# A change to a kernel

A Trainium2 kernel in raw Bass. Each change is traced through the code before it is run; then its result is given, and at the end why.

## The inputs

From the reference program:

~~~python
kernel_name = 'mk_seq_postln_d2_jaxref_r8_bc95f7'
~~~

The reference program's inputs, by name, type and shape:

~~~text
L0_attn_x: float32 [4, 1024, 128]
L0_attn_w_down_q: float32 [64, 128]
L0_attn_w_down_kv: float32 [64, 128]
L0_attn_w_up_q: float32 [1024, 64]
L0_attn_w_up_k: float32 [1024, 64]
L0_attn_w_up_v: float32 [1024, 64]
L0_attn_w_out: float32 [128, 1024]
L0_attn_ln_scale: float32 [128]
L0_attn_ln_bias: float32 [128]
L0_ffn_gate_weight: float32 [8, 128]
L0_ffn_e_score_correction_bias: float32 [8]
L0_ffn_gate_proj: float32 [8, 64, 128]
L0_ffn_up_proj: float32 [8, 64, 128]
L0_ffn_down_proj: float32 [8, 128, 64]
L1_attn_Wq: float32 [128, 128]
L1_attn_Wk: float32 [128, 128]
L1_attn_Wv: float32 [128, 128]
L1_attn_Wo: float32 [128, 128]
L1_ffn_qweights: int32 [6, 128, 128]
L1_ffn_scales: float32 [6, 128, 8]
L1_ffn_biases: float32 [6, 128]
L1_ffn_lora_a: float32 [6, 32, 128]
L1_ffn_lora_b: float32 [6, 128, 32]
L1_ffn_ln_gamma: float32 [3, 128]
L1_ffn_ln_beta: float32 [3, 128]
~~~

## The kernel

This version passes the check below. Parts that the changes do not touch are left out, as marked.

~~~python
from contextlib import ExitStack
import numpy as np
import concourse.bass as bass
from concourse import mybir
ALU = mybir.AluOpType
ACT = mybir.ActivationFunctionType
AX = mybir.AxisListType
F32 = mybir.dt.float32
F32R = mybir.dt.float32r
I32 = mybir.dt.int32
P = 128
B, S, D = 4, 1024, 128
TT = S // P
QC = 512
NQC = S // QC
CT = QC // P
H, DH = 16, 64
PAIRS = H // 2
NP = B * PAIRS
UNITS = NQC * TT
LN_EPS = 1e-5
SUMS_AT, OUT_AT, ADD_AT, NORM_AT, NORM2 = 1, 5, 8, 1, 0
MAX_SLOTS = [0, 0, 0] * 2 + [1, 1, 2] * 8 + [0] * 18
MAX_BEFORE = lambda slot: sum(MAX_SLOTS[:slot])
TURN_AT, PROJECT_AT, HI_AT = 30, [[31, 32], [35, 36]], (14, 15)
SWAP = [i ^ 1 for i in range(32)]
RSQRT_GUESS = 0x5F3759DF
def rsqrt_on_vector(dve, done, base, value, half, guess):
    dve.tensor_scalar(half.bitcast(I32), value.bitcast(I32), 1, None, ALU.logical_shift_right).then_inc(done, 1)
    dve.wait_ge(done, base + 1)
    dve.tensor_scalar(guess.bitcast(I32), half.bitcast(I32), -1, RSQRT_GUESS, ALU.mult, ALU.add).then_inc(done, 1)
    for k in range(3):
        dve.wait_ge(done, base + 3 * k + 2)
        dve.scalar_tensor_tensor(half, guess, -0.5, guess, ALU.mult, ALU.mult).then_inc(done, 1)
        dve.wait_ge(done, base + 3 * k + 3)
        dve.tensor_tensor(half, half, value, ALU.mult).then_inc(done, 1)
        dve.wait_ge(done, base + 3 * k + 4)
        dve.scalar_tensor_tensor(guess, half, 1.5, guess, ALU.add, ALU.mult).then_inc(done, 1)
    dve.wait_ge(done, base + 11)
RSQRT_STEPS = 11
def semaphores(nc, stage, t):
    made, before = [], t.made_before
    t.made_before = made
    def end():
        for s in made:
            nc.gpsimd.sem_clear(s)
        for s in before:
            nc.release_semaphore(s)
    def sem(name):
        made.append(nc.alloc_semaphore(name))
        return made[-1]
    stage.callback(end)
    return sem
def project_inputs(nc, t, d):
    with ExitStack() as ctx:
        sb = lambda n, s, dt=F32: ctx.enter_context(nc.sbuf_tensor(n, s, dt))
        sem = semaphores(nc, ctx, t)
        x_tm = sb("x_tm", [P, 2, TT, D])
        n_tm = sb("n_tm", [P, 2, TT, D])
        h_fm = sb("h_fm", [P, 2, S])
# ... lines 61 to 69 left out
        ps = ctx.enter_context(nc.psum_tensor("ps_a", [P, 8, QC], F32))
# ... lines 71 to 80 left out
        def _(sp):
            for dst, src in ((t.ident[:], d.ident), (wd[:], d.wd), (lnp[:], d.lnp), (wv[:], d.wv), (wo[:], d.wo)):
                sp.dma_start(dst, src).then_inc(weights_in, 16)
            for b in range(B):
                if b >= 2:
                    sp.wait_ge(x_turned, 2 * (b - 1))
                    sp.wait_ge(norm_done, TT * (b - 1))
                sp.dma_start(x_tm[:, b % 2], d.x[b * S:(b + 1) * S, :].rearrange("(t p) f -> p t f", p=P)).then_inc(x_in[b % 2], 16)
            for dst, src in ((t.cos[:], d.cos), (t.sin[:], d.sin)):
                sp.dma_start(dst, src).then_inc(tables_in, 16)
            sp.wait_ge(tables_in, 16 * 2)
# ... lines 92 to 116 left out
        def _(act):
            act.wait_ge(weights_in, 16 * 5)
            for b in range(B):
                for c in range(NQC):
                    at = slice(b * S + c * QC, b * S + (c + 1) * QC)
                    act.wait_ge(x_turned, NQC * b + c + 1)
                    act.mul(t.y_fm[:, at], ps[:, c], 2.0).then_inc(x_copied, 1)
                for c in range(NQC):
                    act.wait_ge(n_turned, NQC * b + c + 1)
# ... lines 126 to 129 left out
                for c in range(NQC):
                    at = slice(b * S + c * QC, b * S + (c + 1) * QC)
                    act.wait_ge(c_done, NQC * b + c + 1)
                    act.copy(t.c_fm[:, at], ps[:, 5 + c]).then_inc(c_copied, 1)
        @block.tensor
        def _(pe):
# ... lines 136 to 171 left out
def latent_attention(nc, t, d):
    with ExitStack() as ctx:
        sb = lambda n, s, dt=F32: ctx.enter_context(nc.sbuf_tensor(n, s, dt))
# ... lines 175 to 177 left out
        q_lo_shift = [[sb(f"q_lo_shift{p}{h}", [P, S], F32R) for h in range(2)] for p in range(2)]
        k_hi_one = [[sb(f"k_hi_one{p}{h}", [P, S], F32R) for h in range(2)] for p in range(2)]
        rot = [sb(f"rot{h}", [P, S]) for h in range(2)]
        swapped = [sb(f"swapped{h}", [P, S]) for h in range(2)]
        probs = [sb(f"probs{i}", [P, 2, QC]) for i in range(4)]
        prob_sum = [sb(f"prob_sum{i}", [P, 2, QC]) for i in range(2)]
        wqk = [sb(f"wqk{i}", [P, 2, P]) for i in range(2)]
        v_now = [sb(f"v_now{i}", [P, TT, DH]) for i in range(2)]
        g_now = [sb(f"g_now{i}", [P, D]) for i in range(2)]
        ones = sb("ones", [P, DH])
        o_raw = sb("o_raw", [P, QC])
        recip = sb("recip", [P, QC])
        o_norm = sb("o_norm", [P, QC])
        maxima = sb("maxima", [P, NQC, 2 * TT])
        shift_tm = sb("shift_tm", [P, 2 * TT])
        shift_fm = sb("shift_fm", [2 * TT, P], F32R)
        ps_s = ctx.enter_context(nc.psum_tensor("ps_s", [P, 2, 2, QC], F32))
        ps_p = ctx.enter_context(nc.psum_tensor("ps_p", [P, S], F32))
        ps_o = ctx.enter_context(nc.psum_tensor("ps_o", [P, QC], F32))
        ps_x = ctx.enter_context(nc.psum_tensor("ps_x", [P, QC], F32))
        const_set = sem("b_const_set")
        wqk_in, vg_in = sem("b_wqk_in"), sem("b_vg_in")
        hi_done, lo_done = sem("b_hi_done"), sem("b_lo_done")
        hi_placed = [sem(f"b_hi_placed{h}") for h in range(2)]
        rest_placed = [sem(f"b_rest_placed{h}") for h in range(2)]
        shift_in = sem("b_shift_in")
        prep_full, prep_read = ([sem(f"b_{n}{c}") for c in range(NQC)] for n in ("prep_full", "prep_read"))
        shift_turned = sem("b_shift_turned")
        sin_done, cos_done, rot_done = sem("b_sin"), sem("b_cos"), sem("b_rot")
        max_done, shift_ready = sem("b_max_done"), sem("b_shift_ready")
        qk_done, exp_done, pv_done, added = sem("b_qk_done"), sem("b_exp_done"), sem("b_pv_done"), sem("b_added")
        o_copied, sum_done, recip_done, norm_done = sem("b_o_copied"), sem("b_sum_done"), sem("b_recip_done"), sem("b_norm_done")
        out_done, y_added = sem("b_out_done"), sem("b_y_added")
        block = ctx.enter_context(nc.Block())
        USES = 2 * TT + 2
        def use(m, r):
            return 2 + USES * (m + 1) + r
        def schedule(emit_step, make_loop):
            where = lambda m: ((m // PAIRS) % B, m % PAIRS)
            emit_step(-1, 1, where, False, True)
            emit_step(0, 0, where, False, True)
            with make_loop(0, (NP - 2) // 2) as i:
                for k in (1, 2):
                    def at(m_minus_n, i=i, k=k):
                        j = k + m_minus_n
                        half = i + j // 2
                        return (half // (PAIRS // 2)) % B, (half % (PAIRS // 2)) * 2 + j % 2
                    emit_step(2 * i + k, k % 2, at, True, True)
            emit_step(NP - 1, (NP - 1) % 2, where, True, False)
        def locate(n, at, m_minus_n):
            return at(n + m_minus_n) if isinstance(n, int) else at(m_minus_n)
        @block.sync
        def _(sp):
            sp.dma_start(wqk[0][:], d.wqk[0]).then_inc(wqk_in, 16)
            sp.wait_ge(wqk_in, 16)
            sp.dma_start(wqk[1][:], d.wqk[1]).then_inc(wqk_in, 16)
            sp.wait_ge(const_set, 9)
            def step(n, p, at, attend, prepare):
                if not prepare:
                    return
                nxt = 1 - p
                hi, lo = ([x[:].bitcast(F32) for x in xs] for xs in (swapped, rot))
                for h in range(2):
                    sp.wait_ge(lo_done, 2 * (n + 1) + h + 1)
                    if h == 0 and not (isinstance(n, int) and n < 1):
                        sp.wait_ge(qk_done, UNITS * n)
                    q2, k2 = q_hi_twice[nxt][h][:].bitcast(F32), k_hi_lo[nxt][h][:].bitcast(F32)
                    for dst, src in ((q2[0:DH], hi[h][0:DH]), (q2[DH:P], hi[h][0:DH]),
                                     (k2[0:DH], hi[h][DH:P]), (k2[DH:P], lo[h][DH:P])):
                        sp.dma_start(dst, src).then_inc(hi_placed[h], 16)
                for h in range(2):
                    for dst, src in ((q_lo_shift[nxt][h], lo[h][0:DH]), (k_hi_one[nxt][h], hi[h][DH:P])):
                        sp.dma_start(dst[0:DH].bitcast(F32), src).then_inc(rest_placed[h], 16)
                b1, pair1 = locate(n, at, 1)
                if not (isinstance(n, int) and n < 1):
                    sp.wait_ge(out_done, 2 * n)
                sp.dma_start(v_now[nxt][:], t.v_tm[:, bass.ds(b1 * TT, TT), :]).then_inc(vg_in, 16)
                sp.dma_start(g_now[nxt][:], t.g_all[:, bass.ds(pair1, 1), :].rearrange("p a o -> p (a o)")).then_inc(vg_in, 16)
                sp.wait_ge(shift_ready, n + 2)
                for h in range(2):
                    sp.dma_start(q_lo_shift[nxt][h][DH:DH + 1, :].bitcast(F32).rearrange("o (t q) -> o t q", t=TT),
                                 shift_fm[h * TT:(h + 1) * TT, :].bitcast(F32)).then_inc(shift_in, 16)
                _, pair = locate(n, at, 3)
                sp.wait_ge(wqk_in, 16 * (n + 3))
                sp.dma_start(wqk[nxt][:], d.wqk[bass.ds(pair, 1)].rearrange("a p h f -> p (a h) f")).then_inc(wqk_in, 16)
# ... lines 263 to 266 left out
        def _(pool):
            for p in range(2):
                for h in range(2):
                    pool.memset(q_lo_shift[p][h][DH:P, :].bitcast(F32), 0.0)
                    pool.memset(k_hi_one[p][h][DH:P, :].bitcast(F32), 0.0).then_inc(const_set, 1)
            def step(n, p, at, attend, prepare):
                if isinstance(n, int) and n < 0:
                    return
                for c in range(NQC):
                    for k in range(1, TT):
                        u = c * TT + k
                        pool.wait_ge(exp_done, UNITS * n + u + 1)
                        if k == 1:
                            if not (isinstance(n, int) and n == 0):
                                pool.wait_ge(sum_done, 2 * n + c - 1)
                        else:
                            pool.wait_ge(added, 7 * (2 * n + c) + k - 1)
                        first = probs[(u - 1) % 4] if k == 1 else prob_sum[c]
                        pool.tensor_tensor(prob_sum[c][:], first[:], probs[u % 4][:], ALU.add).then_inc(added, 1)
            schedule(step, pool.Fori)
        @block.scalar
        def _(act):
            def step(n, p, at, attend, prepare):
                zero = isinstance(n, int) and n == 0
                if isinstance(n, int) and n < 0:
                    for h in range(2):
                        hi(n + 2, h)
                    return
                for u in range(UNITS + (not prepare) * 2):
                    if u < UNITS:
                        act.wait_ge(qk_done, UNITS * n + u + 1)
                        if not (zero and u < 4):
                            act.wait_ge(pv_done, UNITS * n + u - 3)
                            c, k = divmod((u - 4) % UNITS, TT)
                            if u >= 4:
                                act.wait_ge(added, 7 * (2 * n + c) + max(k, 1))
                            else:
                                act.wait_ge(added, 7 * (2 * n - 2 + c) + k)
                        act.activation(probs[u % 4][:], ps_s[:, u % 2], ACT.Exp, scale=DH ** -0.5).then_inc(exp_done, 1)
                    if u == 1 and not zero:
                        copy_o(2 * n - 1)
                    if u == 9:
                        copy_o(2 * n)
                    if u == UNITS + 1:
                        copy_o(2 * n + 1)
                    if prepare and u in HI_AT:
                        hi(n + 2, HI_AT.index(u))
            def hi(m, h):
                act.wait_ge(rot_done, 2 * m + h + 1)
                act.copy(swapped[h][:].bitcast(F32R), rot[h][:]).then_inc(hi_done, 1)
            def copy_o(c):
                act.wait_ge(pv_done, TT * (c + 1))
                if not (isinstance(c, int) and c == 0):
                    act.wait_ge(norm_done, c)
                act.copy(o_raw[:], ps_o[:]).then_inc(o_copied, 1)
# ... lines 322 to 325 left out
        def _(dve):
            dve.memset(ones[:], 1.0).then_inc(const_set, 1)
            for p in range(2):
                for h in range(2):
                    dve.wait_ge(const_set, 5)
                    dve.memset(k_hi_one[p][h][DH:DH + 1, :].bitcast(F32), -1.0).then_inc(const_set, 1)
            def rope(m, base, h):
                done = 2 * m + h
                if not (isinstance(m, int) and m == 0):
                    dve.wait_ge(hi_placed[h], 64 * m)
                    dve.wait_ge(rest_placed[h], 32 * m)
                for c in range(NQC):
                    half = slice(c * QC, (c + 1) * QC)
                    dve.wait_ge(prep_full[c], base + h + 1)
                    dve.tensor_tensor(rot[h][:, half], ps_p[:, half], t.cos[:, half], ALU.mult).then_inc(cos_done, 1)
                    dve.stream_shuffle(swapped[h][:, half], ps_p[:, half], SWAP).then_inc(prep_read[c], 1)
                for c in range(NQC):
                    dve.wait_ge(prep_read[c], base + h + 1)
                dve.tensor_tensor(swapped[h][:], swapped[h][:], t.sin[:], ALU.mult).then_inc(sin_done, 1)
                dve.wait_ge(sin_done, done + 1)
                dve.wait_ge(cos_done, NQC * (done + 1))
                dve.tensor_tensor(rot[h][:], rot[h][:], swapped[h][:], ALU.add).then_inc(rot_done, 1)
            def lo(m, h):
                dve.wait_ge(hi_done, 2 * m + h + 1)
                dve.tensor_tensor(rot[h][:].bitcast(F32R), rot[h][:], swapped[h][:], ALU.subtract).then_inc(lo_done, 1)
            def normalise(c):
                dve.wait_ge(sum_done, c + 1)
                dve.reciprocal(recip[:], ps_x[:]).then_inc(recip_done, 1)
                dve.wait_ge(recip_done, c + 1)
                dve.wait_ge(o_copied, c + 1)
                if not (isinstance(c, int) and c == 0):
                    dve.wait_ge(out_done, c)
                dve.tensor_tensor(o_norm[:], o_raw[:], recip[:], ALU.mult).then_inc(norm_done, 1)
            def add_y(c, batch, half):
                dve.wait_ge(out_done, c + 1)
                if not (isinstance(c, int) and c == 0):
                    dve.wait_ge(y_added, c)
                at = t.y_fm[:, bass.ds(batch * S + half * QC, QC)]
                dve.tensor_tensor(at, at, ps_x[:], ALU.add).then_inc(y_added, 1)
            def step(n, p, at, attend, prepare):
                past = not (isinstance(n, int) and n < 1)
                nxt = 1 - p
                now = not (isinstance(n, int) and n < 0)
                for j in range(2 * TT):
                    if prepare:
                        if j == 0 and now:
                            dve.wait_ge(max_done, n + 1)
                        for c in range(NQC):
                            dve.wait_ge(prep_full[c], use(n, j) + 1)
                            dve.tensor_reduce(maxima[:, c, j:j + 1], ps_p[:, c * QC:(c + 1) * QC],
                                              AX.X, ALU.max).then_inc(prep_read[c], 1)
                    if j == NORM_AT and past:
                        normalise(2 * n - 1)
                    if j == ADD_AT and past:
                        add_y(2 * n - 1, locate(n, at, -1)[0], 1)
                if prepare:
                    for c in range(NQC):
                        dve.wait_ge(prep_read[c], use(n, 2 * TT))
                    if now:
                        dve.wait_ge(shift_turned, n + 1)
                    dve.tensor_tensor(shift_tm[:], maxima[:, 0], maxima[:, 1], ALU.max).then_inc(max_done, 1)
                    dve.wait_ge(shift_turned, n + 2)
                    if now:
                        dve.wait_ge(shift_in, 32 * (n + 1))
                    dve.tensor_copy(shift_fm[:], ps_p[0:2 * TT, 0:P]).then_inc(shift_ready, 1)
                if now and NORM2 == 0:
                    normalise(2 * n)
                if prepare:
                    rope(n + 2, use(n, 2 * TT), 0)
                if now and NORM2 == 1:
                    normalise(2 * n)
                if now:
                    add_y(2 * n, locate(n, at, 0)[0], 0)
                if prepare:
                    rope(n + 2, use(n, 2 * TT), 1)
                    for h in range(2):
                        lo(n + 2, h)
                if not prepare:
                    normalise(2 * n + 1)
                    add_y(2 * n + 1, locate(n, at, 0)[0], 1)
            for h in range(2):
                rope(0, 0, h)
            for h in range(2):
                lo(0, h)
            schedule(step, dve.Fori)
        @block.tensor
        def _(pe):
            pe.wait_ge(const_set, 9)
            def project(m, par, batch, base, h, c):
                if h == 0 and c == 0:
                    pe.wait_ge(wqk_in, 16 * (m + 1))
                if not (isinstance(base, int) and base + h == 0):
                    pe.wait_ge(prep_read[c], base + h)
                if h == 0 and c == 0 and not (isinstance(m, int) and m < 1):
                    pe.wait_ge(shift_ready, m)
                pe.matmul(ps_p[:, c * QC:(c + 1) * QC], wqk[par][:, h],
                          t.c_fm[:, bass.ds(batch * S + c * QC, QC)], start=True, stop=True).then_inc(prep_full[c], 1)
            def scores(n, p, u, heads):
                c, k = divmod(u, TT)
                if 0 in heads and not (isinstance(n, int) and n == 0 and u < 2):
                    pe.wait_ge(exp_done, UNITS * n + u - 1)
                if u == 0 and 0 in heads:
                    pe.wait_ge(shift_in, 32 * (n + 1))
                for h in heads:
                    if u == 0:
                        pe.wait_ge(rest_placed[h], 32 * (n + 1))
                    q, keys = slice(c * QC, (c + 1) * QC), slice(k * P, (k + 1) * P)
                    pe.matmul(ps_s[:, u % 2, h], k_hi_lo[p][h][:, keys], q_hi_twice[p][h][:, q], start=True, stop=False)
                    last = pe.matmul(ps_s[:, u % 2, h], k_hi_one[p][h][:, keys], q_lo_shift[p][h][:, q], start=False, stop=True)
                if 1 in heads:
                    last.then_inc(qk_done, 1)
            def weigh(n, p, u):
                c, k = divmod(u, TT)
                pe.wait_ge(exp_done, UNITS * n + u + 1)
                if k == 0:
                    if u == 0:
                        pe.wait_ge(vg_in, 32 * (n + 1))
                    if not (isinstance(n, int) and n == 0 and c == 0):
                        pe.wait_ge(o_copied, 2 * n + c)
                for h in range(2):
                    last = pe.matmul(ps_o[h * DH:(h + 1) * DH, :], v_now[p][:, k], probs[u % 4][:, h],
                                     start=(k == 0), stop=(k == TT - 1))
                last.then_inc(pv_done, 1)
            def sums(c, half):
                pe.wait_ge(added, 7 * (c + 1))
                if not (isinstance(c, int) and c == 0):
                    pe.wait_ge(y_added, c)
                for h in range(2):
                    last = pe.matmul(ps_x[h * DH:(h + 1) * DH, :], ones[:], prob_sum[half][:, h], start=True, stop=True)
                last.then_inc(sum_done, 1)
            def project_out(c, par):
                pe.wait_ge(norm_done, c + 1)
                pe.matmul(ps_x[:], g_now[par][:], o_norm[:], start=True, stop=True).then_inc(out_done, 1)
            def maximum(n, nxt, j, c):
                h, k = divmod(j, TT)
                if k == 0 and c == 0:
                    pe.wait_ge(hi_placed[h], 64 * (n + 2))
                pe.wait_ge(prep_read[c], use(n, j))
                pe.matmul(ps_p[:, c * QC:(c + 1) * QC], q_hi_twice[nxt][h][:, k * P:(k + 1) * P],
                          k_hi_lo[nxt][h][:, c * QC:(c + 1) * QC], start=True, stop=True).then_inc(prep_full[c], 1)
            def turn_shift(n):
                pe.wait_ge(max_done, n + 2)
                pe.transpose(ps_p[0:2 * TT, 0:P], shift_tm[:], t.ident[:]).then_inc(shift_turned, 1)
            def step(n, p, at, attend, prepare):
                nxt = 1 - p
                past = not (isinstance(n, int) and n < 1)
                now = not (isinstance(n, int) and n < 0)
                def prepare_next(slot):
                    for r in range(MAX_BEFORE(slot), MAX_BEFORE(slot + 1)):
                        maximum(n, nxt, r // NQC, r % NQC)
                    if slot == TURN_AT:
                        turn_shift(n)
                    for h in range(2):
                        for c in range(NQC):
                            if slot == PROJECT_AT[h][c]:
                                project(n + 2, p, locate(n, at, 2)[0], use(n, 2 * TT), h, c)
                for u in range(UNITS):
                    for h in range(2):
                        if now:
                            scores(n, p, u, [h])
                        if prepare:
                            prepare_next(3 * u + h)
                    if u == SUMS_AT and past:
                        sums(2 * n - 1, 1)
                    if u == SUMS_AT + 8 and now:
                        sums(2 * n, 0)
                    if now and u >= 2:
                        weigh(n, p, u - 2)
                    elif past:
                        weigh(n - 1, 1 - p, UNITS - 2 + u)
                    if u == OUT_AT and past:
                        project_out(2 * n - 1, 1 - p)
                    if u == OUT_AT + 8 and now:
                        project_out(2 * n, p)
                    if prepare:
                        prepare_next(3 * u + 2)
                if not prepare:
                    weigh(n, p, UNITS - 2)
                    weigh(n, p, UNITS - 1)
                    sums(2 * n + 1, 1)
                    project_out(2 * n + 1, p)
            for h in range(2):
                for c in range(NQC):
                    project(0, 0, 0, 0, h, c)
            schedule(step, pe.Fori)
LN_STEPS = CT + 7 + RSQRT_STEPS
class Bag:
    pass
def norm_buffers(sb, sem, name):
    w = Bag()
    w.stats = sb(f"{name}_stats", [P, CT, 6])
    w.mean, w.gap, w.sq, w.var, w.half, w.rstd = (sb(f"{name}_{x}", [P, CT]) for x in ("mean", "gap", "sq", "var", "half", "rstd"))
    w.chain = sem(f"{name}_chain")
    return w
def layer_norm(dve, w, base, src, dst, done):
    for k in range(CT):
        dve.bn_stats(w.stats[:, k], src(k)).then_inc(w.chain, 1)
    even, odd, even_sq, odd_sq = (w.stats[:, :, j] for j in (1, 4, 2, 5))
    dve.wait_ge(w.chain, base + CT)
    dve.tensor_tensor(w.mean[:], even, odd, ALU.add).then_inc(w.chain, 1)
    dve.tensor_tensor(w.gap[:], even, odd, ALU.subtract).then_inc(w.chain, 1)
    dve.tensor_tensor(w.sq[:], even_sq, odd_sq, ALU.add).then_inc(w.chain, 1)
    dve.wait_ge(w.chain, base + CT + 3)
    dve.tensor_scalar(w.mean[:], w.mean[:], 0.5, None, ALU.mult).then_inc(w.chain, 1)
    dve.scalar_tensor_tensor(w.gap[:], w.gap[:], 0.25, w.gap[:], ALU.mult, ALU.mult).then_inc(w.chain, 1)
    dve.tensor_scalar(w.sq[:], w.sq[:], 1.0 / D, LN_EPS, ALU.mult, ALU.add).then_inc(w.chain, 1)
    dve.wait_ge(w.chain, base + CT + 6)
    dve.tensor_tensor(w.var[:], w.gap[:], w.sq[:], ALU.add).then_inc(w.chain, 1)
# ... lines 534 to 538 left out
NCH = B * S // QC
LANES = 2
E, EI, EP = 8, 64, 4
NG, GS = 4, 2
ROUTE_STEPS = 16
def experts(nc, t, d):
    with ExitStack() as ctx:
        sb = lambda n, s, dt=F32: ctx.enter_context(nc.sbuf_tensor(n, s, dt))
# ... lines 547 to 573 left out
        ps = [ctx.enter_context(nc.psum_tensor(f"ps_c{x}", [P, 4, QC], F32)) for x in lanes]
        each = lambda n: [sem(f"c_{n}{x}") for x in lanes]
        y_in, y_turned, x1_done, x1_turned, x1_ready = map(each, ("y_in", "y_turned", "x1_done", "x1_turned", "x1_ready"))
        logits_done, scores_ready, route, spread_done = map(each, ("logits_done", "scores_ready", "route", "spread_done"))
# ... lines 578 to 583 left out
        ITER = NCH // LANES
        def column(i, x):
            return bass.ds((i * LANES + x) * QC, QC)
# ... lines 587 to 627 left out
        def _(dve):
            dve.wait_ge(weights_in, 16 * 7)
            with dve.Fori(0, ITER) as i:
                for x in lanes:
                    dve.wait_ge(y_turned[x], i + 1)
                    dve.wait_ge(z_done[x], i)
                    tile = lambda k, x=x: ps[x][:, 0, k * P:(k + 1) * P]
                    layer_norm(dve, ln[x], 2 * LN_STEPS * i, tile, lambda k, x=x: x1_tm[x][:, k], x1_done[x])
                for x in lanes:
                    steps = 0
                    def then(ins, x=x):
                        nonlocal steps
                        steps += 1
                        ins.then_inc(route[x], 1)
                        dve.wait_ge(route[x], ROUTE_STEPS * i + steps)
                    def ranks(out, score, n, before, x=x):
                        g, q = (m[x][:, :, 0:n, 0:n] for m in (gt, eq))
                        b = score.unsqueeze(2).broadcast_to([P, CT, n, n])
                        a = score.unsqueeze(3).broadcast_to([P, CT, n, n])
                        then(dve.tensor_tensor(g, b, a, ALU.is_gt))
                        then(dve.tensor_tensor(q, b, a, ALU.is_equal))
                        then(dve.tensor_tensor(q, q, before[:], ALU.mult))
                        then(dve.tensor_tensor(g, g, q, ALU.add))
                        then(dve.tensor_reduce(out[:], g, AX.X, ALU.add))
                    dve.wait_ge(scores_ready[x], i + 1)
                    then(dve.tensor_tensor(choice[x][:], scores[x][:], bias[:], ALU.add))
# ... lines 654 to 659 left out
                    then(dve.scalar_tensor_tensor(weight[x][:], rank[x][:], 2.0, scores[x][:], ALU.is_lt, ALU.mult))
                    then(dve.tensor_reduce(total[x][:], weight[x][:], AX.X, ALU.add))
                    dve.tensor_scalar(total[x][:], total[x][:], 1e-20, None, ALU.add).then_inc(route[x], 1)
                    assert steps == ROUTE_STEPS - 1 + 0, steps
# ... lines 664 to 684 left out
                for x in lanes:
                    dve.wait_ge(z_done[x], i + 1)
                    dve.wait_ge(x2_kept[x], 16 * i)
                    dve.wait_ge(x2_turned[x], i)
                    layer_norm(dve, ln[x], 2 * LN_STEPS * i + LN_STEPS, lambda k, x=x: z_tm[x][:, k],
                               lambda k, x=x: x2_now[x][:, k], x2_done[x])
        @block.tensor
        def _(pe):
            pe.wait_ge(weights_in, 16 * 7)
            with pe.Fori(0, ITER) as i:
                def turn(bank, src, x):
                    for k in range(CT):
                        last = pe.transpose(ps[x][:, bank, k * P:(k + 1) * P], src(k), t.ident[:])
                    return last
                for x in lanes:
                    pe.wait_ge(y_in[x], 16 * (i + 1))
                    pe.wait_ge(z_done[x], i)
                    turn(0, lambda k: y_now[x][:, k * P:(k + 1) * P], x).then_inc(y_turned[x], 1)
                for x in lanes:
                    pe.wait_ge(x1_done[x], CT * (i + 1))
                    pe.wait_ge(x2_copied[x], i)
                    turn(1, lambda k: x1_tm[x][:, k], x).then_inc(x1_turned[x], 1)
                for x in lanes:
                    pe.wait_ge(x1_ready[x], i + 1)
# ... lines 709 to 712 left out
                for e in range(EP):
                    for x in lanes:
# ... lines 715 to 720 left out
                        if e == 0:
                            pe.wait_ge(spread_done[x], i + 1)
                        two = lambda k: spread[x][:, k, 2 * e:2 * e + 2].rearrange("p e r -> p (e r)")
                        turn(3, two, x).then_inc(gate_up_done[x], 1)
                    for x in lanes:
# ... lines 726 to 730 left out
                for x in lanes:
                    pe.wait_ge(x2_done[x], CT * (i + 1))
                    turn(1, lambda k: x2_now[x][:, k], x).then_inc(x2_turned[x], 1)
AH, AD = 16, 8
AG, AR = 4, 4
SLOT = P // AR
Z_EPS = 1e-6
STEPS = [(c, k) for c in range(NQC) for k in range(CT * (c + 1))]
HALVES = 2 * len(STEPS)
def causal(nc, t, d):
    with ExitStack() as ctx:
        sb = lambda n, s, dt=F32: ctx.enter_context(nc.sbuf_tensor(n, s, dt))
# ... lines 743 to 764 left out
        ps_s = [ctx.enter_context(nc.psum_tensor(f"ps_d_s{i}", [P, 2, QC], F32)) for i in range(2)]
        bank = lambda n: ctx.enter_context(nc.psum_tensor(n, [P, QC], F32))
# ... lines 767 to 772 left out
        o_copied, o_turned, z_ready, z_recip, out_done = map(sem, ("d_o_copied", "d_o_turned", "d_z_ready", "d_z_recip", "d_out_done"))
        each = lambda n: [sem(f"d_{n}{c}") for c in range(NQC)]
        y_turned, y_ready, wo_done, sum_done, x3_done, x3_turned, x3_copied, x3_kept = map(
            each, ("y_turned", "y_ready", "wo_done", "sum_done", "x3_done", "x3_turned", "x3_copied", "x3_kept"))
        block = ctx.enter_context(nc.Block())
        PROJ = AG * NQC
        AHEAD = {(0, 2): 0, (1, 1): 1}
        def each_step():
            for g in range(AG):
                for s, (c, k) in enumerate(STEPS):
                    yield g, s, c, k, max(0, (k - CT * c) * P)
        def copy_o(act, b, g, c):
            n = NQC * g + c - 1
            steps = len(STEPS) * (n // NQC) + (CT if n % NQC == 0 else len(STEPS))
            act.wait_ge(pv_done, len(STEPS) * AG * b + steps)
            act.wait_ge(o_turned, PROJ * b + max(n - 1, 0))
            act.copy(o_rows[n % 2][:], ps_o[:]).then_inc(o_copied, 1)
        @block.sync
        def _(sp):
            for dst, src in ((wq, d.wq1), (wk, d.wk1), (wv, d.wv1), (wo, d.wo1), (rows, d.part_rows), (mask, d.causal_mask)):
                sp.dma_start(dst[:], src).then_inc(weights_in, 16)
            with sp.Fori(0, B) as b:
                sp.wait_ge(proj_done, PROJ * b)
                sp.dma_start(x_now[:], t.y_fm[:, bass.ds(b * S, S)]).then_inc(x_in, 16)
                for c in range(NQC):
                    sp.wait_ge(x3_copied[c], b + 1)
                    sp.dma_start(t.y_fm[:, bass.ds(b * S + c * QC, QC)], x3_fm[c][:]).then_inc(x3_kept[c], 16)
            for c in range(NQC):
                sp.wait_ge(x3_kept[c], 16 * B)
        @block.gpsimd
        def _(pool):
            pool.memset(vx[:], 0.0).then_inc(vx_zero, 1)
            for p in range(2):
                for r in range(AR):
                    pool.memset(q_rows[p][r][:].bitcast(F32), 0.0).then_inc(vx_set, 1)
        @block.scalar
        def _(act):
            act.wait_ge(weights_in, 16 * 6)
            act.wait_ge(vx_set, 2 * AR + 2)
            with act.Fori(0, B) as b:
                def split(g, c):
                    n = PROJ * b + NQC * g + c
                    act.wait_ge(proj_done, n + 1)
                    act.wait_ge(rows_done, n)
                    act.copy(q_hi[:], ps_q[:])
                    act.mul(q_part[:], ps_q[:], rows[:, 0:1])
                    act.copy(k_hi[:], ps_k[:])
                    act.mul(k_part[:], ps_k[:], rows[:, 2:3]).then_inc(split_done, 1)
                split(0, 0)
                split(0, 1)
                for g, s, c, k, off in each_step():
                    for r in range(2):
                        half = HALVES * g + 2 * s + r
                        act.wait_ge(qk_done, HALVES * AG * b + half + 1)
                        act.wait_ge(pv_done, len(STEPS) * AG * b + max(len(STEPS) * g + s - 1, 0))
                        act.activation(a[half % 4][:, :, off:], ps_s[r][:, :, off:], ACT.Square, bias=shift[:],
                                       scale=0.25).then_inc(squared, 1)
# ... lines 830 to 843 left out
        def _(dve):
# ... lines 845 to 849 left out
            with dve.Fori(0, B) as b:
                def make_rows(g, c):
                    n = PROJ * b + NQC * g + c
                    at = slice(c * QC, (c + 1) * QC)
                    dve.wait_ge(split_done, n + 1)
                    dve.wait_ge(qk_done, HALVES * AG * b + max(HALVES * (g - 1), 0))
                    for r in range(AR):
                        q = slice(r * SLOT, (r + 1) * SLOT)
                        dve.scalar_tensor_tensor(q_rows[g % 2][r][q, at], q_hi[q, :].bitcast(F32), rows[q, 1:2], q_part[q, :],
                                                 ALU.mult, ALU.add)
                    dve.scalar_tensor_tensor(k_rows[g % 2][:, at], k_hi[:].bitcast(F32), rows[:, 3:4], k_part[:],
                                             ALU.mult, ALU.add).then_inc(rows_done, 1)
                def normalise(n):
                    g, c = divmod(n, NQC)
                    turned = ps_t[:].rearrange("p (k r f) -> p k r f", k=CT, r=AR)
                    dve.wait_ge(o_turned, PROJ * b + n + 1)
                    dve.wait_ge(out_done, PROJ * b + max(n - 1, 0))
                    dve.tensor_scalar(z[n % 2][:], turned[:, :, :, AD], Z_EPS, None, ALU.add).then_inc(z_ready, 1)
                    dve.wait_ge(z_ready, PROJ * b + n + 1)
                    dve.reciprocal(z[n % 2][:], z[n % 2][:]).then_inc(z_recip, 1)
                    dve.wait_ge(z_recip, PROJ * b + n + 1)
                    to = out_tm[:, CT * c:CT * (c + 1), AR * AD * g:AR * AD * (g + 1)]
                    dve.tensor_tensor(to.rearrange("p k (r f) -> p k r f", r=AR), turned[:, :, :, 0:AD],
                                      z[n % 2][:].unsqueeze(3).broadcast_to([P, CT, AR, AD]), ALU.mult).then_inc(out_done, 1)
# ... lines 874 to 880 left out
                for g, s, c, k, off in each_step():
# ... lines 882 to 895 left out
                    if k == 1 and (g or c):
                        normalise(NQC * g + c - 1)
                normalise(PROJ - 1)
                for c in range(NQC):
                    dve.wait_ge(wo_done[c], b + 1)
                    dve.tensor_tensor(z_tm[c][:], sum_bank[c][:].rearrange("p (k f) -> p k f", k=CT),
                                      t.x2_tm[:, bass.ds(b * TT + c * CT, CT), :], ALU.add).then_inc(sum_done[c], 1)
                for c in range(NQC):
                    dve.wait_ge(sum_done[c], b + 1)
                    dve.wait_ge(x3_turned[c], b)
                    layer_norm(dve, ln[c], LN_STEPS * b, lambda k, c=c: z_tm[c][:, k], lambda k, c=c: x3_tm[c][:, k], x3_done[c])
        @block.tensor
        def _(pe):
            pe.wait_ge(weights_in, 16 * 6)
            pe.wait_ge(vx_set, 2 * AR + 2)
            with pe.Fori(0, B) as b:
                def project(g, c):
                    n = PROJ * b + NQC * g + c
                    at = slice(c * QC, (c + 1) * QC)
                    pe.wait_ge(split_done, n)
                    pe.matmul(ps_q[:], wq[:, g], x_now[:, at], start=True, stop=True)
                    pe.matmul(ps_k[:], wk[:, g], x_now[:, at], start=True, stop=True).then_inc(proj_done, 1)
                def scores(g, s, c, k, off):
                    for r in range(2):
                        half = HALVES * g + 2 * s + r
                        pe.wait_ge(squared, HALVES * AG * b + max(half - 1, 0))
                        for h in range(2):
                            last = pe.matmul(ps_s[r][:, h, off:], k_rows[g % 2][:, k * P:(k + 1) * P],
                                             q_rows[g % 2][2 * r + h][:, c * QC + off:(c + 1) * QC], start=True, stop=True)
                        last.then_inc(qk_done, 1)
                def weigh(g, s, c, k, off):
                    pe.wait_ge(a_ready, HALVES * AG * b + HALVES * g + 2 * s + 2)
                    if k == 0:
                        pe.wait_ge(o_copied, PROJ * b + NQC * g + c)
                    for r in range(AR):
                        half = HALVES * g + 2 * s + r // 2
                        last = pe.matmul(ps_o[r * SLOT:(r + 1) * SLOT, off:], vx[:, k, AR * g + r],
                                         a[half % 4][:, r % 2, off:], start=(k == 0), stop=(k == CT * (c + 1) - 1))
                    last.then_inc(pv_done, 1)
                def turn_o(n):
                    pe.wait_ge(o_copied, PROJ * b + n + 1)
                    pe.wait_ge(out_done, PROJ * b + n)
                    for k in range(CT):
                        last = pe.transpose(ps_t[:, k * P:(k + 1) * P], o_rows[n % 2][:, k * P:(k + 1) * P], t.ident[:])
                    last.then_inc(o_turned, 1)
# ... lines 941 to 948 left out
                pe.wait_ge(v_copied, NQC * (b + 1))
                project(0, 0)
                project(0, 1)
                before = None
                for g, s, c, k, off in each_step():
# ... lines 954 to 959 left out
                    if g < AG - 1 and (c, k) in AHEAD:
                        project(g + 1, AHEAD[c, k])
                    if k == 1 and (g or c):
                        turn_o(NQC * g + c - 1)
# ... lines 964 to 981 left out
QB = 3
LORA = 32
QGROUP = 16
HALF_RANGE = 7.5
def qlora(nc, t, d):
    with ExitStack() as ctx:
        sb = lambda n, s, dt=F32: ctx.enter_context(nc.sbuf_tensor(n, s, dt))
        sem = semaphores(nc, ctx, t)
        lanes = range(LANES)
        NW = 2 * QB
# ... lines 992 to 1005 left out
        ps = [ctx.enter_context(nc.psum_tensor(f"ps_e{x}", [P, 4, QC], F32)) for x in lanes]
        each = lambda n: [sem(f"e_{n}{x}") for x in lanes]
        dequant, lora_done, w_ready, w_turned, w_copied = map(
            sem, ("e_dequant", "e_lora_done", "e_w_ready", "e_w_turned", "e_w_copied"))
# ... lines 1010 to 1014 left out
        ITER = NCH // LANES
# ... lines 1016 to 1030 left out
        def _(act):
            act.wait_ge(weights_in, 16 * 6)
            for m in range(NW):
                act.wait_ge(w_turned, m + 1)
                act.copy(w_t[:, m], ps[1][:, m % 4, 0:P]).then_inc(w_copied, 1)
            with act.Fori(0, ITER) as i:
                for m in range(QB):
                    for x in lanes:
                        act.wait_ge(n_turned[x], QB * i + m + 1)
                        act.wait_ge(lin2_done[x], QB * i + m)
                        act.activation(g_fm[x][:], ps[x][:, 1], ACT.Gelu, bias=cols[:, 1, m:m + 1],
                                       scale=cols[:, 0, m:m + 1]).then_inc(g_ready[x], 1)
        @block.vector
        def _(dve):
# ... lines 1045 to 1054 left out
            with dve.Fori(0, ITER) as i:
                for m in range(QB):
# ... lines 1057 to 1062 left out
                    for x in lanes:
                        n = QB * i + m
                        dve.wait_ge(y_done[x], n + 1)
                        dve.wait_ge(n_turned[x], n)
                        layer_norm(dve, ln[x], LN_STEPS * ((QB + 1) * i + m), lambda k, x=x: y_tm[x][:, k],
                                   lambda k, x=x: n_tm[x][:, k], n_done[x])
                    for x in lanes:
                        n = QB * i + m
# ... lines 1071 to 1077 left out
                for x in lanes:
                    dve.wait_ge(total_turned[x], i + 1)
                    dve.wait_ge(out_kept[x], 16 * i)
                    layer_norm(dve, ln[x], LN_STEPS * ((QB + 1) * i + QB), lambda k, x=x: ps[x][:, 3, k * P:(k + 1) * P],
                               lambda k, x=x: out_tm[x][:, k], out_done[x])
        @block.tensor
        def _(pe):
# ... lines 1085 to 1095 left out
            with pe.Fori(0, ITER) as i:
                for m in range(QB):
                    for x in lanes:
                        n = QB * i + m
                        if m == 0:
                            pe.wait_ge(h_in[x], 16 * (i + 1))
                        else:
                            pe.wait_ge(h_added[x], n)
                        for k in range(CT):
# ... lines 1105 to 1123 left out
def build(nc, d):
    with ExitStack() as ctx:
        t = Bag()
        t.made_before = []
        t.ident = ctx.enter_context(nc.sbuf_tensor("ident", [P, P], F32))
        t.y_fm = ctx.enter_context(nc.sbuf_tensor("y_fm", [P, B * S], F32))
        with ExitStack() as attention:
            t.cos = attention.enter_context(nc.sbuf_tensor("cos", [P, S], F32))
            t.sin = attention.enter_context(nc.sbuf_tensor("sin", [P, S], F32))
            t.c_fm = attention.enter_context(nc.sbuf_tensor("c_fm", [P, B * S], F32))
            t.v_tm = attention.enter_context(nc.sbuf_tensor("v_tm", [P, B * TT, DH], F32))
            t.g_all = attention.enter_context(nc.sbuf_tensor("g_all", [P, PAIRS, D], F32))
            project_inputs(nc, t, d)
            latent_attention(nc, t, d)
        t.x2_tm = ctx.enter_context(nc.sbuf_tensor("x2_tm", [P, B * TT, D], F32))
# ... lines 1139 to 1141 left out
def lay_out(i):
# ... lines 1143 to 1151 left out
    sign = np.tile(np.array([-1.0, 1.0], f32), P // 2)[:, None]
    rows = np.tile(np.repeat(np.arange(DH // 2), 2), 2)
    tiled = lambda a: np.ascontiguousarray(np.broadcast_to(a, (P, CT) + a.shape))
    before = lambda n: tiled(np.tril(np.ones((n, n), f32), -1))
    gp, up = (f["L0_ffn_" + n].reshape(EP, P, D).transpose(2, 0, 1) for n in ("gate_proj", "up_proj"))
    kinds = {"q": [0, 1, 0, 1], "k": [0, 0, 1, 1]}
    is_lo = {n: np.tile(np.repeat(np.array(v, f32), AD), AR) for n, v in kinds.items()}
    four = lambda w: np.ascontiguousarray(np.broadcast_to(
        w.reshape(AG, AR, 1, AD, D), (AG, AR, 4, AD, D)).reshape(AG, P, D).transpose(2, 0, 1))
    return {
# ... lines 1162 to 1190 left out
def kernel(**inputs):
    from concourse import bacc
    from concourse.bass_utils import run_bass_kernel_spmd
    nc = bacc.Bacc("TRN2", target_bir_lowering=False, num_devices=1)
    arrays = lay_out(inputs)
    d = Bag()
    for name, a in arrays.items():
        d.__dict__[name] = nc.dram_tensor(f"in_{name}", a.shape, mybir.dt.from_np(a.dtype), kind="ExternalInput").ap()
    d.out = nc.dram_tensor("out", (B * S, D), F32, kind="ExternalOutput").ap()
    build(nc, d)
    r = run_bass_kernel_spmd(nc, [{f"in_{n}": a for n, a in arrays.items()}], core_ids=[0])
    return r.results[0]["out"].reshape(B, S, D)
~~~

## The check

Each version is built for the chip and then run in the instruction-level simulator with its race detector on. The run must end, and the outputs must be finite and agree with the reference within bounds. A version can fail by a data race, a semaphore race, a deadlock, NaN or inf, wrong values, a read of memory that it has not written, or a refusal by the build. The simulator fills memory that was never written with NaN and refuses most reads of bytes that still belong to an earlier tile.

## Change 1, to the kernel above

~~~diff
--- before.py
+++ after.py
@@ -19,10 +19,11 @@
 NP = B * PAIRS
 UNITS = NQC * TT
 LN_EPS = 1e-5
-SUMS_AT, OUT_AT, ADD_AT, NORM_AT, NORM2 = 1, 5, 8, 1, 0
-MAX_SLOTS = [0, 0, 0] * 2 + [1, 1, 2] * 8 + [0] * 18
+MAX_SLOTS = [0] * 6 + [1, 1, 2] * 4 + [0] * 12 + [1, 1, 2] * 4 + [0, 0, 0] * 2
 MAX_BEFORE = lambda slot: sum(MAX_SLOTS[:slot])
-TURN_AT, PROJECT_AT, HI_AT = 30, [[31, 32], [35, 36]], (14, 15)
+PROJECT_AT, TURN_AT = [[18, 20], [22, 25]], 42
+SUMS_AT, OUT_AT, HI_AT = (1, 10), (4, 13), (9, 10)
+NORM_AT, ADD_AT, LO_AT = (0, 11), (5, 16), (9, 10)
 SWAP = [i ^ 1 for i in range(32)]
 RSQRT_GUESS = 0x5F3759DF
 def rsqrt_on_vector(dve, done, base, value, half, guess):
@@ -210,6 +211,8 @@
         out_done, y_added = sem("b_out_done"), sem("b_y_added")
         block = ctx.enter_context(nc.Block())
         USES = 2 * TT + 2
+        max_use = lambda j: j if j < TT else j + 2
+        ROPE_USE = TT
         def use(m, r):
             return 2 + USES * (m + 1) + r
         def schedule(emit_step, make_loop):
@@ -367,20 +370,31 @@
                 nxt = 1 - p
                 now = not (isinstance(n, int) and n < 0)
                 for j in range(2 * TT):
-                    if prepare:
-                        if j == 0 and now:
-                            dve.wait_ge(max_done, n + 1)
-                        for c in range(NQC):
-                            dve.wait_ge(prep_full[c], use(n, j) + 1)
-                            dve.tensor_reduce(maxima[:, c, j:j + 1], ps_p[:, c * QC:(c + 1) * QC],
-                                              AX.X, ALU.max).then_inc(prep_read[c], 1)
-                    if j == NORM_AT and past:
+                    if j == NORM_AT[0] and past:
                         normalise(2 * n - 1)
-                    if j == ADD_AT and past:
+                    if j == ADD_AT[0] and past:
                         add_y(2 * n - 1, locate(n, at, -1)[0], 1)
+                    if j == NORM_AT[1] and now:
+                        normalise(2 * n)
+                    if j == ADD_AT[1] and now:
+                        add_y(2 * n, locate(n, at, 0)[0], 0)
+                    if not prepare:
+                        continue
+                    if j == TT:
+                        for h in range(2):
+                            rope(n + 2, use(n, ROPE_USE), h)
+                    for h in range(2):
+                        if j == LO_AT[h]:
+                            lo(n + 2, h)
+                    if j == 0 and now:
+                        dve.wait_ge(max_done, n + 1)
+                    for c in range(NQC):
+                        dve.wait_ge(prep_full[c], use(n, max_use(j)) + 1)
+                        dve.tensor_reduce(maxima[:, c, j:j + 1], ps_p[:, c * QC:(c + 1) * QC],
+                                          AX.X, ALU.max).then_inc(prep_read[c], 1)
                 if prepare:
                     for c in range(NQC):
-                        dve.wait_ge(prep_read[c], use(n, 2 * TT))
+                        dve.wait_ge(prep_read[c], use(n, USES))
                     if now:
                         dve.wait_ge(shift_turned, n + 1)
                     dve.tensor_tensor(shift_tm[:], maxima[:, 0], maxima[:, 1], ALU.max).then_inc(max_done, 1)
@@ -388,18 +402,11 @@
                     if now:
                         dve.wait_ge(shift_in, 32 * (n + 1))
                     dve.tensor_copy(shift_fm[:], ps_p[0:2 * TT, 0:P]).then_inc(shift_ready, 1)
-                if now and NORM2 == 0:
-                    normalise(2 * n)
-                if prepare:
-                    rope(n + 2, use(n, 2 * TT), 0)
-                if now and NORM2 == 1:
-                    normalise(2 * n)
                 if now:
-                    add_y(2 * n, locate(n, at, 0)[0], 0)
-                if prepare:
-                    rope(n + 2, use(n, 2 * TT), 1)
-                    for h in range(2):
-                        lo(n + 2, h)
+                    if NORM_AT[1] == 2 * TT:
+                        normalise(2 * n)
+                    if ADD_AT[1] == 2 * TT:
+                        add_y(2 * n, locate(n, at, 0)[0], 0)
                 if not prepare:
                     normalise(2 * n + 1)
                     add_y(2 * n + 1, locate(n, at, 0)[0], 1)
@@ -416,8 +423,6 @@
                     pe.wait_ge(wqk_in, 16 * (m + 1))
                 if not (isinstance(base, int) and base + h == 0):
                     pe.wait_ge(prep_read[c], base + h)
-                if h == 0 and c == 0 and not (isinstance(m, int) and m < 1):
-                    pe.wait_ge(shift_ready, m)
                 pe.matmul(ps_p[:, c * QC:(c + 1) * QC], wqk[par][:, h],
                           t.c_fm[:, bass.ds(batch * S + c * QC, QC)], start=True, stop=True).then_inc(prep_full[c], 1)
             def scores(n, p, u, heads):
@@ -460,7 +465,9 @@
                 h, k = divmod(j, TT)
                 if k == 0 and c == 0:
                     pe.wait_ge(hi_placed[h], 64 * (n + 2))
-                pe.wait_ge(prep_read[c], use(n, j))
+                if j == 0 and c == 0 and not (isinstance(n, int) and n < 0):
+                    pe.wait_ge(shift_ready, n + 1)
+                pe.wait_ge(prep_read[c], use(n, max_use(j)))
                 pe.matmul(ps_p[:, c * QC:(c + 1) * QC], q_hi_twice[nxt][h][:, k * P:(k + 1) * P],
                           k_hi_lo[nxt][h][:, c * QC:(c + 1) * QC], start=True, stop=True).then_inc(prep_full[c], 1)
             def turn_shift(n):
@@ -478,24 +485,24 @@
                     for h in range(2):
                         for c in range(NQC):
                             if slot == PROJECT_AT[h][c]:
-                                project(n + 2, p, locate(n, at, 2)[0], use(n, 2 * TT), h, c)
+                                project(n + 2, p, locate(n, at, 2)[0], use(n, ROPE_USE), h, c)
                 for u in range(UNITS):
                     for h in range(2):
                         if now:
                             scores(n, p, u, [h])
                         if prepare:
                             prepare_next(3 * u + h)
-                    if u == SUMS_AT and past:
+                    if u == SUMS_AT[0] and past:
                         sums(2 * n - 1, 1)
-                    if u == SUMS_AT + 8 and now:
+                    if u == SUMS_AT[1] and now:
                         sums(2 * n, 0)
                     if now and u >= 2:
                         weigh(n, p, u - 2)
                     elif past:
                         weigh(n - 1, 1 - p, UNITS - 2 + u)
-                    if u == OUT_AT and past:
+                    if u == OUT_AT[0] and past:
                         project_out(2 * n - 1, 1 - p)
-                    if u == OUT_AT + 8 and now:
+                    if u == OUT_AT[1] and now:
                         project_out(2 * n, p)
                     if prepare:
                         prepare_next(3 * u + 2)
~~~

### Trace

**1. Hunks in order.**
- Constants: MAX_SLOTS, TURN_AT 42, PROJECT_AT [[18,20],[22,25]], and SUMS/OUT/HI/NORM/ADD/LO positions. NORM2 goes.
- `max_use` and `ROPE_USE = 8`: renumber the uses of ps_p banks 0 and 1 (prep_full, prep_read).
- DVE step: normalise and add_y move. rope sits before maxima j=8, `lo` at j=9 and 10. The final wait becomes `use(n, USES)`.
- DVE tail: the ropes and lo's leave, and add_y(2n) stays.
- PE project: loses `wait_ge(shift_ready, m)`.
- PE maximum: gains `shift_ready, n + 1` at j=0, c=0, and waits on max_use.
- PE step: projects use ROPE_USE, and SUMS/OUT are indexed.

**2. Slot table.** 6+12+12+12+6 = 48 slots, with sum 16+16 = 32. Slots 6–17 (u=2–5) give j=0..7. Slots 18, 20, 22, 25 give the projects (u=6, 6, 7, 8). Slots 30–41 (u=10–13) give j=8..15. Slot 42 (u=14) is the turn. All 16 maxima are issued on both banks, before the turn.

**3. Use numbers.** use(m,r) = 2+18(m+1)+r. Issue order per bank is maxima r=0..7, project r=8,9, maxima r=10..17, and max_use(8)=10, max_use(15)=17.
- n=-1: j=0 waits prep_read 2 (the two opening ropes). Project h=0 waits 10, h=1 waits 11, j=8 waits 12. The final DVE wait is 20.
- n=0: j=0 waits 20, exactly the previous total.
- n=30: j=0 waits 560, the last is 577, and the end is 578.

DVE waits `prep_full >= base + h + 1` = use(n,8)+1 or +2, which matches PE. The sine multiply's `prep_read[c], base + h + 1` covers its own shuffles, so this same-engine read after write has its semaphore.

**4. Bank 0 and the turn.** Does losing the wait in project let bank 0 be overwritten before shift_fm is copied? The transpose is now the last use in a step. The next write there is maximum(n+1, j=0, c=0), which waits `shift_ready, n + 1` in its own n. For n=0 that is 1, set by the copy of step -1. Bank 1 is not touched by the turn. In the other direction, turn_shift waits max_done n+2, and that tensor_tensor follows prep_read = use(n,18), so DVE has read everything. No collision remains.

**5. wqk.** The removed wait might also have protected wqk. project(n+2) reads wqk[p] after wqk_in 16(n+3), filled by SP in step n-1. SP in step n writes wqk[1-p] only after shift_ready n+2. Its last reader was project(n+1) in step n-1. n=-1 reads wqk[1], loaded at the start (wqk_in 32).

**6. rot and swapped.** rope(n+2) now comes earlier, while SP may still be placing pair n+1. The lines `dve.wait_ge(hi_placed[h], 64 * m)` and `rest_placed[h], 32 * m` with m=n+2 demand all DMAs through SP step n; for n=-1 these are 64 and 32. SP issues those before its waits for out_done and shift_ready, so it reaches them. ACT's `hi` waits rot_done, after DVE's add has read swapped. `lo` waits hi_done. Both orders are closed.

**7. lo is now done early: can SP run ahead?** SP step n+1 wants lo_done of pair n+2, available at j=10. But SP step n must first pass `shift_ready, n + 2`, which follows all maxima of step n. So PE's hi_placed waits for step n cannot meet step n+1's increments. The write to q_hi_twice[p] still has qk_done 16(n+1). For SP step 0 there is no qk wait, but it writes parity 1, whose only reader so far is nothing: maxima of step -1 read parity 0. For rest_placed, PE's wait of 32(n+1) at u=0 may run beside SP step n's increments. All 32(n+1) had already landed, since rope(n+1) waited on them before lo(n+1) released SP. That wait cannot pass on a wrong mixture.

**8. Cycle through hi and lo.** ACT halts after exp 9 for rot_done of h=0. That needs projects at u=6, hence exps up to 5, and DVE through j=7. DVE's j=0 normalise(2n-1) needs sum_done 2n (PE u=1) and o_copied 2n (ACT u=1, after weigh 15 at PE u=1). Maxima begin at u=2, so DVE is not needed earlier. add_y(2n-1) before j=5 needs project_out at u=4, before which PE issues only up to j=4, whose wait is on j=3. Fine.

At u=10, slot 30 waits for rope h=1's shuffle, which needs projects at u=7,8 and no ACT work. PE's weigh(8) needs copy_o(2n), which ACT issues at u=9 ahead of hi. copy_o needs weigh(7), PE u=9. Slot 33 (j=10) needs DVE's read of j=9, behind lo h=0, behind ACT's hi at u=9. Slot 35 (j=11) needs lo h=1, behind exp 10, whose scores precede slot 31. No cycle there.

**9. Cycle through normalise(2n).** It stands before maxima j=11 and needs sum_done 2n+1. sums(2n,0) is issued at u=10 before slot 32, needing added 7(2n+1), that is exps to 7, and y_added 2n from j=5. project_out(2n) at u=13 needs norm_done 2n+1; DVE reaches it after j=10, issued at u=11. add_y(2n) follows the turn and needs out_done 2n+1 from u=13, before slot 42. The next sums(2n+1), at u=1 of step n+1, waits y_added 2n+1: reachable.

**10. ps_x, o_raw, prob_sum.** sums(c) waits y_added c, and project_out(c) waits norm_done c+1, after the reciprocal has read ps_x. copy_o(c) waits norm_done c. Pool's k=1 waits sum_done 2n+c-1, still the last reader of prob_sum[c]. Moving sums to u=10 only delays that count. v_now and g_now reload after out_done 2n, now from u=4, past weigh(n-1,15) at u=1; TensorE matmuls complete in program order.

**11. Ends.** n=-1: past and now are false; j=8 does rope(1), and ACT does hi(1,·) in its special case. n=0: only c=0 work, with y_added and out_done waits skipped properly. n=31: DVE does 61 (j=0,5), normalise 62 at j=11 ahead of `continue`, add_y(62) because ADD_AT[1]==16, then 63. PE's tail sums(63) waits y_added 63. Each c appears once and in order, so counts hold.

**12. maxima, shift_tm, operands.** j=0 waits max_done n+1 before overwriting maxima. The combine waits prep_read use(n,18), covering every reduce. The unchanged shift_turned and shift_in waits protect shift_tm and shift_fm. No new operand forms or tiles appear. The end-of-schedule lines (263–266, 322–325) are left out; the final totals they could wait on are unchanged.

**13. Weighing.** No fault was found. The riskiest new access is the early rope(n+2) into rot and swapped, closed by the hi_placed and rest_placed waits. Next comes the bank 0 handover, closed by `pe.wait_ge(shift_ready, n + 1)`. The arithmetic is the same, merely rescheduled, so a pass is forecast.

Verdict before the run: it passes the check (chance of passing: 91 in 100).

### Result

The version passed the check.

## Why change 1 passed

A near version deadlocked:

~~~text
DeadlockException: Deadlock detected!
simulate(): machine quiescent with 27 timeline(s) still parked — deadlock:
  Core 0: PE waits for DVE, DVE waits for PE.
  The program has branches, so an instruction said to be still to come may never run.
  Core 0: PE is stuck at I-2558 (Matmult, kernel.py:457): b_norm_done (Sem146) is 0 and must be >= 1. DVE I-1841 (TensorTensor, kernel.py:361) would add 1, but comes 4 instructions after I-1835, where DVE is stuck; 7 more instructions would add to it.
  Core 0: DVE is stuck at I-1835 (EventSemaphore, just before kernel.py:400): b_
~~~

From that version to this one:

~~~diff
--- before.py
+++ after.py
@@ -22,7 +22,7 @@
 MAX_SLOTS = [0] * 6 + [1, 1, 2] * 4 + [0] * 12 + [1, 1, 2] * 4 + [0, 0, 0] * 2
 MAX_BEFORE = lambda slot: sum(MAX_SLOTS[:slot])
-PROJECT_AT, TURN_AT = [[18, 20], [22, 25]], 44
-SUMS_AT, OUT_AT, HI_AT = (1, 10), (4, 14), (9, 10)
-NORM_AT, ADD_AT, LO_AT = 0, 5, (9, 11)
+PROJECT_AT, TURN_AT = [[18, 20], [22, 25]], 42
+SUMS_AT, OUT_AT, HI_AT = (1, 10), (4, 13), (9, 10)
+NORM_AT, ADD_AT, LO_AT = (0, 11), (5, 16), (9, 10)
 SWAP = [i ^ 1 for i in range(32)]
 RSQRT_GUESS = 0x5F3759DF
@@ -371,8 +371,12 @@
                 now = not (isinstance(n, int) and n < 0)
                 for j in range(2 * TT):
-                    if j == NORM_AT and past:
+                    if j == NORM_AT[0] and past:
                         normalise(2 * n - 1)
-                    if j == ADD_AT and past:
+                    if j == ADD_AT[0] and past:
                         add_y(2 * n - 1, locate(n, at, -1)[0], 1)
+                    if j == NORM_AT[1] and now:
+                        normalise(2 * n)
+                    if j == ADD_AT[1] and now:
+                        add_y(2 * n, locate(n, at, 0)[0], 0)
                     if not prepare:
                         continue
@@ -400,6 +404,8 @@
                     dve.tensor_copy(shift_fm[:], ps_p[0:2 * TT, 0:P]).then_inc(shift_ready, 1)
                 if now:
-                    normalise(2 * n)
-                    add_y(2 * n, locate(n, at, 0)[0], 0)
+                    if NORM_AT[1] == 2 * TT:
+                        normalise(2 * n)
+                    if ADD_AT[1] == 2 * TT:
+                        add_y(2 * n, locate(n, at, 0)[0], 0)
                 if not prepare:
                     normalise(2 * n + 1)
~~~

The place most likely to break is the order of `normalise(2 * n)`, `project_out(2 * n, p)` and the turn. PE issues the output projection at u=13, before slot 42 (u=14), and it waits for norm_done 2n+1. DVE cannot pass `dve.wait_ge(shift_turned, n + 2)` until that turn. So `normalise(2 * n)` must stand before this wait. `if j == NORM_AT[1] and now:` puts it ahead of reduction 11. Its inputs are ready by then: sums at PE u=10, ACT's copy at u=9.

The near version had the output at u=14 and the turn at slot 44, the last slot of u=14, so the projection also came first. Its normalise stood only after the shift copy. The message fits: PE is at a Matmult with b_norm_done 0, needing 1, which is n=0. DVE's TensorTensor that would add 1 comes 4 instructions after the wait where DVE is stuck. The name of that wait is cut off, but the wait stands just before line 400, which by the hunk header is the `shift_fm` copy, and the message says that DVE waits for PE. Of the two waits before that copy, shift_turned is raised by PE and shift_in by SP's DMAs, so it is shift_turned.

Moving the output to 13 and the turn to 42 alone keeps the projection before the turn, so by the code the cycle would remain (not run). `add_y(2 * n, ...)` may stay after the turn, since out_done 2n+1 comes from u=13 and PE waits for y_added 2n+1 only in sums(2n+1), after the turn. The deciding rule, that each engine meets its waits in program order, is visible in the code and the message.

On a chip. No chip run of this version is shown, and a pass in the simulator leaves that open.

The trace in hindsight. The forecast was right. Step 9 decided it: normalise(2n) before maxima j=11, sums at u=10, the projection at u=13 and add_y after the turn. It did not spell out that a normalise after the turn would close a cycle, and it did not name the wait on shift_turned there, but its order puts the normalise ahead of that wait.

Step 8 has a slip: "hence exps up to 5". At u=6, scores and weigh wait for exp_done 16n+5, which is exps 0 to 4 in the numbering used by "exp 9"; the conclusion stands. The slot table and the counts 2, 10, 11, 12, 20, 560, 577 and 578 recount correctly.

Step 12 rests in part on left-out lines 263 to 266 and 322 to 325; the pass settles that doubt for the simulator only.

To carry over. When work on two in-order engines is rescheduled, check for each wait that its producer stands before any wait on the other engine's later work: here normalise(2n) must precede DVE's wait for the turn, because PE projects the output before turning.
